# A change to a kernel

A Trainium2 kernel in raw Bass. Each change is traced through the code before it is run; then its result is given, and at the end why.

## The inputs

From the reference program:

~~~python
kernel_name = 'mk_cond_resid_d4_seqx_r8_8ac655'
~~~

The reference program's inputs, by name, type and shape:

~~~text
x: float32 [8, 128, 512]
condB_coeff: float32 [8]
itok_B_0_2: int32 [8]
itok_B_14_62: int32 [8]
itok_B_3_7: int32 [8]
mask_Bx4096x4096_ik1: int32 [8, 512, 512]
L0_cond_W: float32 [512, 512]
L0_cond_b: float32 [512]
L1_cond_W: float32 [512, 512]
L1_cond_lora_A: float32 [5, 512, 32]
L1_cond_lora_B_w: float32 [512, 32]
L2_cond_W: float32 [512, 512]
L2_cond_b: float32 [512]
L2_cond_lora_A: float32 [64, 512, 16]
L2_cond_lora_B: float32 [64, 512, 16]
L3_cond_A: float32 [8, 512, 16]
L3_cond_B: float32 [8, 16, 512]
~~~

## The kernel

This version passes the check below.

~~~python
from contextlib import ExitStack
import concourse.bass as bass
from concourse import mybir
P = 128
F32 = mybir.dt.float32
F32R = mybir.dt.float32r
I32 = mybir.dt.int32
ALU = mybir.AluOpType
ACT = mybir.ActivationFunctionType
def lora_stack_kernel(nc, x, coeff, idx1, idx2, idx3, mask, w0, b0, w1, a1, b1, w2, b2, a2, bm2, a3, bm3, consts, out):
    B, S, D = x.shape
    C = D // P
    NPAIR = B // 2
    R1 = a1.shape[2]
    R2 = a2.shape[2]
    R3 = bm3.shape[2]
    Q = 4
    SCALE1, SCALE2 = 0.5, 2.0
    W2B = 2 * S
    assert S == P and R1 * Q == P and 2 * R2 * Q == P and 2 * R3 * Q == P
    groups = [("x", 0), ("x", 1), ("x1", 0), ("x1", 1)]
    for p in range(NPAIR - 1):
        groups += [("x", 2 * p + 2), ("x1", 2 * p + 2), ("x", 2 * p + 3), ("x1", 2 * p + 3)]
    number = {g: n for n, g in enumerate(groups)}
    low_number = {(layer, p): 3 * p + layer - 1 for p in range(NPAIR) for layer in (1, 2, 3)}
    raws = [("m", 0), ("m", 1), ("w", 1), ("m", 2), ("w", 2)] + [("m", b) for b in range(3, B)]
    RAW = 4
    raw_number = {g: n for n, g in enumerate(raws)}
    with ExitStack() as ctx:
        def sb(name, shape, dt=F32):
            return ctx.enter_context(nc.sbuf_tensor(name, shape, dt))
        def ps(name, shape):
            return ctx.enter_context(nc.psum_tensor(name, shape, F32))
        def sem(name):
            return ctx.enter_context(nc.semaphore(name))
        ident = sb("ident", [P, P])[:, :]
        pairmask = sb("pairmask", [P, W2B])[:, :]
        idx_sb = sb("idx_sb", [1, 3 * B], I32)
        coeff_sb = sb("coeff_sb", [P, B])
        coeff2 = sb("coeff2", [P, B])
        ncoeff = sb("ncoeff", [P, B])
        xsum = sb("xsum", [P, B])
        b0_sb = sb("b0_sb", [P, D])
        b2_sb = sb("b2_sb", [P, C])
        junk = sb("junk", [P, D], mybir.dt.bfloat16)
        raw = [sb(f"raw{i}", [P, C, D]) for i in range(RAW)]
        x_in = [sb(f"x_in{i}", [P, 2, D]) for i in range(2)]
        a1_in = sb("a1_in", [P, C, 4, R1])
        a2_in = sb("a2_in", [P, C, 4, R2])
        b3_in = sb("b3_in", [P, C, 4, R3])
        b1_in = sb("b1_in", [P, D])
        rows_in = sb("rows_in", [P, 2, 2, D])
        w0t = sb("w0t", [P, C, D])
        w1t = [sb(f"w1t_{s}", [P, C, D], F32R) for s in ("hi", "lo")]
        w2t = [sb(f"w2t_{s}", [P, C, D], F32R) for s in ("hi", "lo")]
        e_hi_sb = [sb(f"e_hi{i}", [P, C, D], F32R) for i in range(2)]
        e_sum_sb = [sb(f"e_sum{i}", [P, C, D]) for i in range(2)]
        e_lo_sb = [sb(f"e_lo{i}", [P, C, D], F32R) for i in range(2)]
        xt = [[sb(f"xt{i}_{s}", [P, C, S], F32R) for s in ("hi", "lo")] for i in range(2)]
        x1_sb = [sb(f"x1_{i}", [P, D]) for i in range(2)]
        x1t = [sb(f"x1t_{s}", [P, C, W2B], F32R) for s in ("hi", "lo")]
        x2t = [sb(f"x2t_{s}", [P, C, W2B], F32R) for s in ("hi", "lo")]
        x3t_whole = sb("x3t_whole", [P, C, W2B])
        x3t = [sb(f"x3t_{s}", [P, C, W2B], F32R) for s in ("hi", "lo")]
        a1_st = sb("a1_st", [P, C, 2, Q, R1], F32R)
        a2_st = sb("a2_st", [P, C, Q, 2 * R2], F32R)
        b3_st = sb("b3_st", [P, C, Q, 2 * R3], F32R)
        b1_st = sb("b1_st", [P, D], F32R)
        b2_st = sb("b2_st", [P, D], F32R)
        a3_st = sb("a3_st", [P, D], F32R)
        low_sb = sb("low_sb", [P, W2B], F32R)
        out_sb = [sb(f"out_sb{i}", [P, D]) for i in range(2)]
        ps_a = [ps(f"ps_a{i}", [P, D]) for i in range(2)]
        ps_t = [ps(f"ps_t{i}", [P, C, P]) for i in range(2)]
        ps_l = [ps(f"ps_l{i}", [P, D])[:, 0:W2B] for i in range(2)]
        ps_low = ps("ps_low", [P, D])
        ps_o = ps("ps_o", [P, D])
        ident_in = sem("ident_in")
        pairmask_in = sem("pairmask_in")
        coeff_in = sem("coeff_in")
        bias_in = sem("bias_in")
        idx_in = sem("idx_in")
        w0_in = [sem(f"w0_in{h}") for h in range(2)]
        raw_in = [[sem(f"raw{i}_in{h}") for h in range(2)] for i in range(RAW)]
        x_arrived = [sem(f"x_arrived{i}") for i in range(2)]
        b1_arrived = sem("b1_arrived")
        rows_spread = [sem(f"rows_spread{p}") for p in range(NPAIR)]
        picked_a1 = [sem(f"picked_a1_{p}") for p in range(NPAIR)]
        picked = [sem(f"picked{p}") for p in range(NPAIR)]
        w0_ready = [sem(f"w0_ready{h}") for h in range(2)]
        diag_added = {k: sem(f"diag{k}_added") for k in (1, 2)}
        w_hi = {k: sem(f"w{k}_hi") for k in (1, 2)}
        w_lo = {k: [sem(f"w{k}_lo_dve"), sem(f"w{k}_lo_pool")] for k in (1, 2)}
        x3_kept = sem("x3_kept")
        coeff_ready = sem("coeff_ready")
        row_hi = {g: sem(f"{g}_rows_hi") for g in ("b1", "b2", "a3")}
        row_done = {g: sem(f"{g}_rows_done") for g in ("b1", "b2", "a3")}
        a1_hi = sem("a1_hi")
        a2_hi = sem("a2_hi")
        b3_hi = sem("b3_hi")
        a1_done = sem("a1_done")
        a2_done = sem("a2_done")
        b3_done = sem("b3_done")
        xsum_done = sem("xsum_done")
        tr_ready = sem("tr_ready")
        tr_hi = sem("tr_hi")
        tr_done = sem("tr_done")
        e_sum = sem("e_sum")
        e_hi = sem("e_hi")
        e_lo = [sem("e_lo_dve"), sem("e_lo_pool")]
        a_ready = sem("a_ready")
        x1_done = sem("x1_done")
        low_ready = sem("low_ready")
        low_hi = sem("low_hi")
        low_done = sem("low_done")
        l_ready = sem("l_ready")
        l_hi = sem("l_hi")
        l_done = sem("l_done")
        o_ready = sem("o_ready")
        o_done = sem("o_done")
        out_sent = [sem(f"out_sent{i}") for i in range(2)]
        block = ctx.enter_context(nc.Block())
        @block.sync
        def _(sp):
            def load_half(dst, src, h, arrived):
                part = slice(2 * h, 2 * h + 2)
                sp.dma_start(dst[:, part, :], src.rearrange("(c p) n -> p c n", p=P)[:, part, :]).then_inc(arrived, 16)
            def load_raw(kind, n, halves=(0, 1)):
                i = raw_number[kind, n]
                if i >= RAW:
                    was, m = raws[i - RAW]
                    if was == "m":
                        sp.wait_ge(e_sum, 2 * m + 2)
                    else:
                        sp.wait_ge(w_lo[m][0], C // 2)
                        sp.wait_ge(w_lo[m][1], C // 2)
                if kind == "w":
                    src, dst = {1: w1, 2: w2}[n], raw[i % RAW][:, :, :]
                else:
                    src, dst = mask[n], raw[i % RAW][:, :, :].bitcast(I32)
                for h in halves:
                    load_half(dst, src, h, raw_in[i % RAW][h])
            def load_x(p):
                if p >= 2:
                    sp.wait_ge(tr_ready, number["x", 2 * p - 3] + 1)
                    sp.wait_ge(xsum_done, 2 * p - 2)
                sp.dma_start(x_in[p % 2][:, :, :],
                             x[2 * p:2 * p + 2].rearrange("b s d -> s b d")).then_inc(x_arrived[p % 2], 16)
            def index(k, b, n):
                return sp.value_load(idx_sb[0:1, k * B + b:k * B + b + 1], min_val=0, max_val=n - 1)
            def pick_a1(p):
                if p >= 2:
                    sp.wait_ge(a1_done, 2 * p - 2)
                for b in (2 * p, 2 * p + 1):
                    i1 = index(0, b, a1.shape[0])
                    sp.dma_start(a1_in[:, :, b % 4, :],
                                 a1[bass.ds(i1, 1)].rearrange("l (c p) r -> p (l c) r", p=P)).then_inc(picked_a1[p], 16)
            def pick(p):
                if p >= 2:
                    sp.wait_ge(a2_done, p - 1)
                    sp.wait_ge(b3_done, p - 1)
                    sp.wait_ge(row_done["b2"], p - 1)
                    sp.wait_ge(row_done["a3"], p - 1)
                for b in (2 * p, 2 * p + 1):
                    i2 = index(1, b, a2.shape[0])
                    sp.dma_start(a2_in[:, :, b % 4, :],
                                 a2[bass.ds(i2, 1)].rearrange("l (c p) r -> p (l c) r", p=P)).then_inc(picked[p], 16)
                    sp.dma_start(rows_in[R2 * (b % 2):R2 * (b % 2) + R2, p % 2, 0, :],
                                 bm2[bass.ds(i2, 1)].rearrange("l r o -> (l r) o")).then_inc(picked[p], 16)
                    i3 = index(2, b, a3.shape[0])
                    sp.dma_start(rows_in[R3 * (b % 2):R3 * (b % 2) + R3, p % 2, 1, :],
                                 a3[bass.ds(i3, 1)].rearrange("l r o -> (l r) o")).then_inc(picked[p], 16)
                    sp.dma_start(b3_in[:, :, b % 4, :],
                                 bm3[bass.ds(i3, 1)].rearrange("l (c p) r -> p (l c) r", p=P)).then_inc(picked[p], 16)
            def spread(p):
                sp.wait_ge(picked[p], 16 * 8)
                for g in range(1, Q):
                    sp.dma_start(rows_in[g * R1:(g + 1) * R1, p % 2, :, :], rows_in[0:R1, p % 2, :, :])\
                      .then_inc(rows_spread[p], 16)
            sp.dma_start(ident, consts[:, 0:P]).then_inc(ident_in, 16)
            for h in range(2):
                load_half(w0t, w0, h, w0_in[h])
                load_raw("m", 0, (h,))
                if h == 0:
                    load_x(0)
            for k, src in enumerate((idx1, idx2, idx3)):
                sp.dma_start(idx_sb[0:1, k * B:(k + 1) * B], src.rearrange("(a n) -> a n", a=1)).then_inc(idx_in, 16)
            load_raw("m", 1)
            load_raw("w", 1)
            sp.wait_ge(idx_in, 48)
            pick_a1(0)
            for g in range(Q):
                sp.dma_start(b1_in[g * R1:(g + 1) * R1, :], b1).then_inc(b1_arrived, 16)
            load_x(1)
            load_raw("m", 2)
            load_raw("w", 2)
            pick(0)
            load_raw("m", 3)
            spread(0)
            for p in range(NPAIR):
                if p + 2 < NPAIR:
                    load_x(p + 2)
                    load_raw("m", 2 * p + 4)
                    load_raw("m", 2 * p + 5)
                if p + 1 < NPAIR:
                    pick_a1(p + 1)
                    pick(p + 1)
                    spread(p + 1)
                for b in (2 * p, 2 * p + 1):
                    sp.wait_ge(o_done, b + 1)
                    sp.dma_start(out[b], out_sb[b % 2][:, :]).then_inc(out_sent[b % 2], 16)
            for i in range(2):
                sp.wait_ge(out_sent[i], 16 * NPAIR)
        @block.gpsimd
        def _(pool):
            def w_rest(k, w):
                for c in range(C // 2, C):
                    pool.wait_ge(w_hi[k], c + 1)
                    nc.gpsimd.tensor_tensor(w[1][:, c, :], raw[raw_number["w", k] % RAW][:, c, :],
                                            w[0][:, c, :].bitcast(F32), ALU.subtract).then_inc(w_lo[k][1], 1)
            def e_rest(b):
                pool.wait_ge(e_hi, 2 * b + 2)
                part = slice(C // 2, C)
                nc.gpsimd.tensor_tensor(e_lo_sb[b % 2][:, part, :], e_sum_sb[b % 2][:, part, :],
                                        e_hi_sb[b % 2][:, part, :].bitcast(F32), ALU.subtract).then_inc(e_lo[1], 1)
            def b3_rest(p):
                pool.wait_ge(b3_hi, p + 1)
                src = b3_in[:, :, p % 2 * 2:p % 2 * 2 + 2, :].rearrange("p c b r -> p c (b r)")
                nc.gpsimd.tensor_tensor(b3_st[:, :, Q - 1, :], src, b3_st[:, :, 0, :].bitcast(F32),
                                        ALU.subtract).then_inc(b3_done, 1)
            def diagonal(k):
                i = raw_number["w", k]
                for c in range(C):
                    if c % 2 == 0:
                        pool.wait_ge(raw_in[i % RAW][c // 2], 16 * (i // RAW + 1))
                    d = raw[i % RAW][:, c, c * P:(c + 1) * P]
                    nc.gpsimd.tensor_tensor(d, d, ident, ALU.add).then_inc(diag_added[k], 1)
            pool.dma_start(coeff_sb[:, :], coeff.partition_broadcast(P)).then_inc(coeff_in, 16)
            pool.wait_ge(raw_in[raw_number["m", 0]][0], 16)
            pool.dma_start(pairmask, consts[:, P:P + W2B]).then_inc(pairmask_in, 16)
            pool.dma_start(b0_sb[:, :], b0.partition_broadcast(P)).then_inc(bias_in, 16)
            pool.dma_start(b2_sb[:, :], b2.rearrange("(c p) -> p c", p=P),
                           allow_slow_non_contiguous=True).then_inc(bias_in, 16)
            e_rest(0)
            diagonal(1)
            e_rest(1)
            w_rest(1, w1t)
            e_rest(2)
            w_rest(2, w2t)
            for p in range(NPAIR - 1):
                e_rest(2 * p + 3)
                b3_rest(p)
                if 2 * p + 4 < B:
                    e_rest(2 * p + 4)
            b3_rest(NPAIR - 1)
        @block.tensor
        def _(pe):
            def group(g, src):
                n = number[g]
                if n >= 2:
                    pe.wait_ge(tr_done, n - 1)
                for c in range(C):
                    last = pe.transpose(ps_t[n % 2][:, c, :], src[:, c * P:(c + 1) * P], ident)
                last.then_inc(tr_ready, 1)
            def x_turn(b):
                pe.wait_ge(x_arrived[b // 2 % 2], 16 * (b // 4 + 1))
                group(("x", b), x_in[b // 2 % 2][:, b % 2, :])
            def x1_turn(b):
                pe.wait_ge(x1_done, b + 1)
                group(("x1", b), x1_sb[b % 2])
            def keep_busy(n):
                for _ in range(n):
                    pe.matmul(ps_o[:, 0:P], ident, ident, is_transpose=True, start=True, stop=True)
            def natural(b, fill=None):
                pe.wait_ge(tr_done, number["x", b] + 1)
                if b >= 2:
                    pe.wait_ge(x1_done, b - 1)
                if b % 2 == 0 and b >= 4:
                    pe.wait_ge(o_done, b - 2)
                xh, xl = xt[b % 2]
                eh, el = e_hi_sb[b % 2], e_lo_sb[b % 2]
                for c in range(C):
                    if c % 2 == 0:
                        pe.wait_ge(e_hi, 2 * b + c // 2 + 1)
                    pe.matmul(ps_a[b % 2][:, :], xh[:, c, :], eh[:, c, :], start=(c == 0), stop=False)
                    pe.matmul(ps_a[b % 2][:, :], xl[:, c, :], eh[:, c, :], start=False, stop=False)
                if fill:
                    fill()
                for c in range(C):
                    if c % 2 == 0:
                        pe.wait_ge(e_lo[c // 2], b + 1)
                    last = pe.matmul(ps_a[b % 2][:, :], xh[:, c, :], el[:, c, :], start=False, stop=(c == C - 1))
                last.then_inc(a_ready, 1)
            def low(layer, p, src, stack):
                n = low_number[layer, p]
                if n:
                    pe.wait_ge(low_done, n)
                if layer == 1:
                    for b in range(2):
                        if b == 1:
                            pe.wait_ge(tr_done, number["x1", 2 * p + 1] + 1)
                        for c in range(C):
                            for s in range(2):
                                last = pe.matmul(ps_low[:, b * S:(b + 1) * S], stack[:, c, b, :, :],
                                                 src[s][:, c, b * S:b * S + S],
                                                 start=(c == 0 and s == 0), stop=(c == C - 1 and s == 1))
                else:
                    for c in range(C):
                        pe.wait_ge(l_done, 8 * p + 4 * (layer - 2) + c + 1)
                        for s in range(2):
                            last = pe.matmul(ps_low[:, 0:W2B], stack[:, c, :, :], src[s][:, c, :],
                                             start=(c == 0 and s == 0), stop=(c == C - 1 and s == 1))
                last.then_inc(low_ready, 1)
            def turned(layer, p, src, w, second, fill):
                for o in range(C):
                    if (layer == 1) == (o >= 2):
                        pe.wait_ge(l_done, 8 * p + o - 1 + 4 * (layer - 1))
                    elif p or layer == 2:
                        pe.wait_ge(x3_kept, C * p + o - 1)
                    cols = slice(o * P, (o + 1) * P)
                    for c in range(C):
                        pe.matmul(ps_l[o % 2], w[0][:, c, cols], src[0][:, c, :], start=(c == 0), stop=False)
                        pe.matmul(ps_l[o % 2], w[0][:, c, cols], src[1][:, c, :], start=False, stop=False)
                        pe.matmul(ps_l[o % 2], w[1][:, c, cols], src[0][:, c, :], start=False, stop=False)
                    if o == 0:
                        pe.wait_ge(low_done, low_number[layer, p] + 1)
                        if layer == 1:
                            pe.wait_ge(row_done["b1"], 1)
                        else:
                            pe.wait_ge(row_done["b2"], p + 1)
                    pe.matmul(ps_l[o % 2], second[:, cols], low_sb[:, :], start=False, stop=True)\
                        .then_inc(l_ready, 1)
                    fill(o)
            def layer1(p):
                def fill(o):
                    if o == 0 and p + 1 < NPAIR:
                        x_turn(2 * p + 2)
                pe.wait_ge(tr_done, number["x1", 2 * p] + 1)
                pe.wait_ge(a1_done, 2 * p + 2)
                low(1, p, x1t, a1_st)
                if p == 0:
                    for part in w_lo[1]:
                        pe.wait_ge(part, C // 2)
                turned(1, p, x1t, w1t, b1_st, fill)
            def layer2(p):
                def fill(o):
                    if o == 0 and p + 1 < NPAIR:
                        x1_turn(2 * p + 2)
                    if o == 1 and p + 1 < NPAIR:
                        x_turn(2 * p + 3)
                pe.wait_ge(a2_done, p + 1)
                low(2, p, x2t, a2_st)
                if p == 0:
                    for part in w_lo[2]:
                        pe.wait_ge(part, C // 2)
                turned(2, p, x2t, w2t, b2_st, fill)
            def layer3(p):
                pe.wait_ge(b3_done, p + 1)
                low(3, p, x3t, b3_st)
                banks = (ps_o, ps_a[0])
                if p:
                    pe.wait_ge(o_done, 2 * p)
                pe.wait_ge(x1_done, min(2 * p + 3, B))
                for b in range(2):
                    for c in range(C):
                        if b == 0:
                            pe.wait_ge(x3_kept, C * p + c + 1)
                        pe.matmul(banks[b][:, c * P:(c + 1) * P], x3t_whole[:, c, b * S:(b + 1) * S], ident,
                                  is_transpose=True, start=(c == 0), stop=False, skip_group_check=True)
                if p + 1 < NPAIR:
                    x1_turn(2 * p + 3)
                pe.wait_ge(low_done, low_number[3, p] + 1)
                pe.wait_ge(row_done["a3"], p + 1)
                for b in range(2):
                    pe.matmul(banks[b][:, :], low_sb[:, b * S:(b + 1) * S], a3_st[:, :], start=False, stop=True,
                              skip_group_check=True).then_inc(o_ready, 1)
            pe.wait_ge(ident_in, 16)
            keep_busy(20)
            x_turn(0)
            x_turn(1)
            keep_busy(8)
            natural(0)
            natural(1, lambda: x1_turn(0))
            keep_busy(6)
            x1_turn(1)
            for p in range(NPAIR):
                layer1(p)
                if p + 1 < NPAIR:
                    natural(2 * p + 2)
                layer2(p)
                if p + 1 < NPAIR:
                    natural(2 * p + 3)
                layer3(p)
        @block.scalar
        def _(act):
            def round_group(g, dst):
                act.wait_ge(tr_ready, number[g] + 1)
                act.activation(dst, ps_t[number[g] % 2][:, :, :], ACT.Copy).then_inc(tr_hi, 1)
            def x_sum(b):
                act.wait_ge(x_arrived[b // 2 % 2], 16 * (b // 4 + 1))
                act.wait_ge(coeff_ready, 2)
                if b:
                    act.wait_ge(xsum_done, b)
                act.activation(junk[:, :], x_in[b // 2 % 2][:, b % 2, :], ACT.Copy, scale=ncoeff[:, b:b + 1],
                               accum_out=xsum[:, b:b + 1]).then_inc(xsum_done, 1)
            def x_round(b):
                if b >= 2:
                    act.wait_ge(a_ready, b - 1)
                round_group(("x", b), xt[b % 2][0][:, :, :])
            def e_round(b, h):
                act.wait_ge(e_sum, 2 * b + h + 1)
                if b >= 2:
                    act.wait_ge(a_ready, b - 1)
                part = slice(2 * h, 2 * h + 2)
                act.activation(e_hi_sb[b % 2][:, part, :], e_sum_sb[b % 2][:, part, :], ACT.Copy).then_inc(e_hi, 1)
            def x1_round(b):
                round_group(("x1", b), x1t[0][:, :, (b % 2) * S:(b % 2 + 1) * S])
            def rows_round(g, p, dst, src, scale):
                if p:
                    act.wait_ge(*{"b2": (l_ready, 8 * p), "a3": (o_ready, 2 * p)}[g])
                act.activation(dst[:, :], src, ACT.Copy, scale=scale).then_inc(row_hi[g], 1)
            def block_round(layer, p, o):
                act.wait_ge(l_ready, 8 * p + 4 * (layer - 1) + o + 1)
                if layer == 1:
                    act.activation(x2t[0][:, o, :], ps_l[o % 2], ACT.Copy).then_inc(l_hi, 1)
                else:
                    if p and o == 0:
                        act.wait_ge(o_ready, 2 * p)
                    act.activation(x3t_whole[:, o, :], ps_l[o % 2], ACT.Identity, bias=b2_sb[:, o:o + 1])\
                       .then_inc(x3_kept, 1)
                    act.wait_ge(x3_kept, C * p + o + 1)
                    act.activation(x3t[0][:, o, :], x3t_whole[:, o, :], ACT.Copy).then_inc(l_hi, 1)
            def outs(p):
                for b in range(2):
                    act.wait_ge(o_ready, 2 * p + b + 1)
                    if p:
                        act.wait_ge(out_sent[b], 16 * p)
                    act.activation(out_sb[b][:, :], (ps_o, ps_a[0])[b][:, :], ACT.Copy).then_inc(o_done, 1)
            def pair_of(t, p):
                return t[:, :, p % 2 * 2:p % 2 * 2 + 2, :].rearrange("p c b r -> p c (b r)")
            def b2_round(p):
                act.wait_ge(rows_spread[p], 16 * 3)
                rows_round("b2", p, b2_st, rows_in[:, p % 2, 0, :], SCALE2)
            def a3_round(p):
                act.wait_ge(rows_spread[p], 16 * 3)
                rows_round("a3", p, a3_st, rows_in[:, p % 2, 1, :], 1.0)
            def a1_stack(p):
                act.wait_ge(picked_a1[p], 16 * 2)
                if p:
                    act.wait_ge(low_ready, low_number[1, p - 1] + 1)
                for b in range(2):
                    act.activation(a1_st[:, :, b, 0:Q - 1, :],
                                   a1_in[:, :, p % 2 * 2 + b, :].unsqueeze(2).broadcast_to([P, C, Q - 1, R1]),
                                   ACT.Copy).then_inc(a1_hi, 1)
            def a2_stack(p):
                act.wait_ge(picked[p], 16 * 8)
                if p:
                    act.wait_ge(low_ready, low_number[2, p - 1] + 1)
                act.activation(a2_st[:, :, 0:Q - 1, :],
                               pair_of(a2_in, p).unsqueeze(2).broadcast_to([P, C, Q - 1, 2 * R2]),
                               ACT.Copy).then_inc(a2_hi, 1)
            def b3_stack(p):
                act.wait_ge(picked[p], 16 * 8)
                if p:
                    act.wait_ge(low_ready, low_number[3, p - 1] + 1)
                act.activation(b3_st[:, :, 0:Q - 1, :],
                               pair_of(b3_in, p).unsqueeze(2).broadcast_to([P, C, Q - 1, 2 * R3]),
                               ACT.Copy).then_inc(b3_hi, 1)
            def w_round(k, w, blocks):
                for c in blocks:
                    act.wait_ge(diag_added[k], c + 1)
                    act.activation(w[0][:, c, :], raw[raw_number["w", k] % RAW][:, c, :], ACT.Copy)\
                       .then_inc(w_hi[k], 1)
            e_round(0, 0)
            x_round(0)
            x_round(1)
            e_round(0, 1)
            x_sum(0)
            e_round(1, 0)
            e_round(1, 1)
            x_sum(1)
            w_round(1, w1t, (0, 1))
            a1_stack(0)
            x1_round(0)
            w_round(1, w1t, (2, 3))
            act.wait_ge(b1_arrived, 16 * Q)
            rows_round("b1", 0, b1_st, b1_in[:, :], SCALE1)
            x1_round(1)
            act.wait_ge(bias_in, 32)
            e_round(2, 0)
            block_round(1, 0, 0)
            x_round(2)
            e_round(2, 1)
            block_round(1, 0, 1)
            w_round(2, w2t, (0,))
            block_round(1, 0, 2)
            w_round(2, w2t, (1, 2))
            block_round(1, 0, 3)
            w_round(2, w2t, (3,))
            a2_stack(0)
            x_sum(2)
            b2_round(0)
            e_round(3, 0)
            a1_stack(1)
            block_round(2, 0, 0)
            x1_round(2)
            block_round(2, 0, 1)
            e_round(3, 1)
            x_round(3)
            b3_stack(0)
            block_round(2, 0, 2)
            a3_round(0)
            block_round(2, 0, 3)
            x_sum(3)
            e_round(4, 0)
            a2_stack(1)
            b2_round(1)
            x1_round(3)
            outs(0)
            e_round(4, 1)
            for p in range(1, NPAIR):
                more = p + 1 < NPAIR
                block_round(1, p, 0)
                if more:
                    x_round(2 * p + 2)
                block_round(1, p, 1)
                b3_stack(p)
                if more:
                    e_round(2 * p + 3, 0)
                block_round(1, p, 2)
                a3_round(p)
                block_round(1, p, 3)
                if more:
                    e_round(2 * p + 3, 1)
                    x_sum(2 * p + 2)
                    a1_stack(p + 1)
                block_round(2, p, 0)
                if more:
                    x1_round(2 * p + 2)
                block_round(2, p, 1)
                if more:
                    x_round(2 * p + 3)
                if 2 * p + 4 < B:
                    e_round(2 * p + 4, 0)
                block_round(2, p, 2)
                block_round(2, p, 3)
                if more:
                    x_sum(2 * p + 3)
                if 2 * p + 4 < B:
                    e_round(2 * p + 4, 1)
                if more:
                    a2_stack(p + 1)
                    b2_round(p + 1)
                    x1_round(2 * p + 3)
                outs(p)
        @block.vector
        def _(dve):
            def rest_group(g, dst, hi):
                dve.wait_ge(tr_hi, number[g] + 1)
                dve.tensor_tensor(dst, ps_t[number[g] % 2][:, :, :], hi.bitcast(F32), ALU.subtract)\
                   .then_inc(tr_done, 1)
            def x_rest(b):
                rest_group(("x", b), xt[b % 2][1][:, :, :], xt[b % 2][0][:, :, :])
            def w0_diagonal(h):
                dve.wait_ge(w0_in[h], 16)
                for c in (2 * h, 2 * h + 1):
                    d = w0t[:, c, c * P:(c + 1) * P]
                    dve.tensor_tensor(d, d, ident, ALU.add).then_inc(w0_ready[h], 1)
                dve.wait_ge(w0_ready[h], 2)
            def e_build(b, h):
                if b == 0:
                    w0_diagonal(h)
                i = raw_number["m", b]
                dve.wait_ge(raw_in[i % RAW][h], 16 * (i // RAW + 1))
                part = slice(2 * h, 2 * h + 2)
                if b >= 2:
                    dve.wait_ge(e_lo[h], b - 1)
                dve.scalar_tensor_tensor(e_sum_sb[b % 2][:, part, :], raw[i % RAW][:, part, :].bitcast(I32),
                                         coeff2[:, b:b + 1], w0t[:, part, :], ALU.mult, ALU.add).then_inc(e_sum, 1)
            def e_rest(b):
                dve.wait_ge(e_hi, 2 * b + 1)
                part = slice(0, C // 2)
                dve.tensor_tensor(e_lo_sb[b % 2][:, part, :], e_sum_sb[b % 2][:, part, :],
                                  e_hi_sb[b % 2][:, part, :].bitcast(F32), ALU.subtract).then_inc(e_lo[0], 1)
            def x1_take(b):
                dve.wait_ge(a_ready, b + 1)
                dve.wait_ge(xsum_done, b + 1)
                if b >= 2:
                    dve.wait_ge(tr_ready, number["x1", b - 2] + 1)
                dve.scalar_tensor_tensor(x1_sb[b % 2][:, :], ps_a[b % 2][:, :], xsum[:, b:b + 1], b0_sb[:, :],
                                         ALU.add, ALU.add).then_inc(x1_done, 1)
            def x1_rest(b):
                cols = slice((b % 2) * S, (b % 2 + 1) * S)
                rest_group(("x1", b), x1t[1][:, :, cols], x1t[0][:, :, cols])
            def third_rows(g, p, t, src, scale):
                dve.wait_ge(row_hi[g], p + 1)
                part = t[2 * R1:3 * R1, :]
                dve.scalar_tensor_tensor(part, src[2 * R1:3 * R1], scale, part.bitcast(F32), ALU.mult, ALU.subtract)\
                   .then_inc(row_done[g], 1)
            def low_take(layer, p):
                n = low_number[layer, p]
                dve.wait_ge(low_ready, n + 1)
                rows = slice(R1, 2 * R1)
                if layer == 1:
                    dve.tensor_copy(low_sb[:, :], ps_low[:, 0:W2B]).then_inc(low_hi, 1)
                    dve.wait_ge(low_hi, n + 1)
                    dve.tensor_tensor(low_sb[rows, :], ps_low[rows, 0:W2B], low_sb[rows, :].bitcast(F32),
                                      ALU.subtract).then_inc(low_done, 1)
                    return
                if n == 1:
                    dve.wait_ge(pairmask_in, 16)
                dve.tensor_tensor(low_sb[:, :], ps_low[:, 0:W2B], pairmask, ALU.mult).then_inc(low_hi, 1)
                dve.wait_ge(low_hi, n + 1)
                for b in range(2):
                    cols = slice(b * S, (b + 1) * S)
                    last = dve.scalar_tensor_tensor(low_sb[rows, cols], ps_low[rows, cols],
                                                    pairmask[rows, b * S:b * S + 1], low_sb[rows, cols].bitcast(F32),
                                                    ALU.mult, ALU.subtract)
                last.then_inc(low_done, 1)
            def block_rest(layer, p, o):
                dve.wait_ge(l_hi, 8 * p + 4 * (layer - 1) + o + 1)
                if layer == 1:
                    dve.tensor_tensor(x2t[1][:, o, :], ps_l[o % 2], x2t[0][:, o, :].bitcast(F32),
                                      ALU.subtract).then_inc(l_done, 1)
                else:
                    dve.tensor_tensor(x3t[1][:, o, :], x3t_whole[:, o, :], x3t[0][:, o, :].bitcast(F32),
                                      ALU.subtract).then_inc(l_done, 1)
            def w_rest(k, w):
                for c in range(C // 2):
                    dve.wait_ge(w_hi[k], c + 1)
                    dve.tensor_tensor(w[1][:, c, :], raw[raw_number["w", k] % RAW][:, c, :],
                                      w[0][:, c, :].bitcast(F32), ALU.subtract).then_inc(w_lo[k][0], 1)
            def diagonal(k):
                i = raw_number["w", k]
                for c in range(C):
                    if c % 2 == 0:
                        dve.wait_ge(raw_in[i % RAW][c // 2], 16 * (i // RAW + 1))
                    d = raw[i % RAW][:, c, c * P:(c + 1) * P]
                    dve.tensor_tensor(d, d, ident, ALU.add).then_inc(diag_added[k], 1)
            def a1_rest(p):
                for b in range(2):
                    dve.wait_ge(a1_hi, 2 * p + b + 1)
                    dve.tensor_tensor(a1_st[:, :, b, Q - 1, :], a1_in[:, :, p % 2 * 2 + b, :],
                                      a1_st[:, :, b, 0, :].bitcast(F32), ALU.subtract).then_inc(a1_done, 1)
            def a2_rest(p):
                dve.wait_ge(a2_hi, p + 1)
                src = a2_in[:, :, p % 2 * 2:p % 2 * 2 + 2, :].rearrange("p c b r -> p c (b r)")
                dve.tensor_tensor(a2_st[:, :, Q - 1, :], src, a2_st[:, :, 0, :].bitcast(F32),
                                  ALU.subtract).then_inc(a2_done, 1)
            def b2_rest(p):
                third_rows("b2", p, b2_st, rows_in[:, p % 2, 0, :], SCALE2)
            def a3_rest(p):
                third_rows("a3", p, a3_st, rows_in[:, p % 2, 1, :], 1.0)
            dve.wait_ge(coeff_in, 16)
            dve.tensor_scalar(ncoeff[:, :], coeff_sb[:, :], -1.0, None, ALU.mult).then_inc(coeff_ready, 1)
            dve.tensor_scalar(coeff2[:, :], coeff_sb[:, :], 2.0, None, ALU.mult).then_inc(coeff_ready, 1)
            dve.wait_ge(coeff_ready, 2)
            dve.wait_ge(ident_in, 16)
            e_build(0, 0)
            x_rest(0)
            x_rest(1)
            e_build(0, 1)
            e_build(1, 0)
            e_rest(0)
            e_build(1, 1)
            e_rest(1)
            dve.wait_ge(bias_in, 32)
            x1_take(0)
            w_rest(1, w1t)
            a1_rest(0)
            x1_rest(0)
            x1_take(1)
            third_rows("b1", 0, b1_st, b1_in, SCALE1)
            x1_rest(1)
            e_build(2, 0)
            low_take(1, 0)
            e_build(2, 1)
            block_rest(1, 0, 0)
            x_rest(2)
            block_rest(1, 0, 1)
            diagonal(2)
            block_rest(1, 0, 2)
            e_rest(2)
            block_rest(1, 0, 3)
            a2_rest(0)
            w_rest(2, w2t)
            e_build(3, 0)
            x1_take(2)
            b2_rest(0)
            low_take(2, 0)
            a1_rest(1)
            block_rest(2, 0, 0)
            x1_rest(2)
            e_build(3, 1)
            block_rest(2, 0, 1)
            x_rest(3)
            e_rest(3)
            block_rest(2, 0, 2)
            a3_rest(0)
            block_rest(2, 0, 3)
            e_build(4, 0)
            x1_take(3)
            low_take(3, 0)
            a2_rest(1)
            b2_rest(1)
            x1_rest(3)
            e_build(4, 1)
            for p in range(1, NPAIR):
                more = p + 1 < NPAIR
                low_take(1, p)
                if p == 1:
                    e_rest(4)
                elif more:
                    e_build(2 * p + 3, 0)
                block_rest(1, p, 0)
                if more:
                    x_rest(2 * p + 2)
                block_rest(1, p, 1)
                if p == 1:
                    e_build(5, 0)
                if more:
                    e_build(2 * p + 3, 1)
                block_rest(1, p, 2)
                block_rest(1, p, 3)
                a3_rest(p)
                if more:
                    e_rest(2 * p + 3)
                    x1_take(2 * p + 2)
                low_take(2, p)
                if more:
                    a1_rest(p + 1)
                block_rest(2, p, 0)
                if more:
                    x1_rest(2 * p + 2)
                if 2 * p + 4 < B:
                    e_build(2 * p + 4, 0)
                block_rest(2, p, 1)
                if more:
                    x_rest(2 * p + 3)
                block_rest(2, p, 2)
                if 2 * p + 4 < B:
                    e_build(2 * p + 4, 1)
                block_rest(2, p, 3)
                if 2 * p + 4 < B:
                    e_rest(2 * p + 4)
                if more:
                    x1_take(2 * p + 3)
                low_take(3, p)
                if more:
                    a2_rest(p + 1)
                    b2_rest(p + 1)
                    x1_rest(2 * p + 3)
_INS = ["x", "condB_coeff", "itok_B_0_2", "itok_B_14_62", "itok_B_3_7", "mask_Bx4096x4096_ik1",
        "L0_cond_W", "L0_cond_b", "L1_cond_W", "L1_cond_lora_A", "L1_cond_lora_B_w",
        "L2_cond_W", "L2_cond_b", "L2_cond_lora_A", "L2_cond_lora_B", "L3_cond_A", "L3_cond_B"]
def kernel(**inputs):
    import numpy as _np
    import concourse.bacc as _bacc
    from concourse import mybir as _mybir
    from concourse.bass_utils import run_bass_kernel_spmd as _run
    nc = _bacc.Bacc("TRN2", target_bir_lowering=False, num_devices=1)
    arrays, args = {}, []
    turned = {"L0_cond_W", "L1_cond_W", "L1_cond_lora_B_w", "L2_cond_W", "L2_cond_lora_B", "L3_cond_A", "L3_cond_B"}
    for name in _INS:
        a = _np.asarray(inputs[name])
        a = _np.ascontiguousarray(a.swapaxes(-1, -2) if name in turned else a)
        arrays[f"in_{name}_dram"] = a
        args.append(nc.dram_tensor(f"in_{name}_dram", a.shape, _mybir.dt.from_np(a.dtype), kind="ExternalInput").ap())
    rows, half = _np.arange(128) // 16 % 2, _np.arange(256) // 128
    consts = _np.concatenate([_np.eye(128, dtype=_np.float32),
                              (rows[:, None] == half[None, :]).astype(_np.float32)], axis=1)
    arrays["consts_dram"] = _np.ascontiguousarray(consts)
    args.append(nc.dram_tensor("consts_dram", consts.shape, _mybir.dt.float32, kind="ExternalInput").ap())
    args.append(nc.dram_tensor("out_dram", (8, 128, 512), _mybir.dt.float32, kind="ExternalOutput").ap())
    lora_stack_kernel(nc, *args)
    r = _run(nc, [arrays], core_ids=[0])
    return r.results[0]["out_dram"]
~~~

## The check

Each version is built for the chip and then run in the instruction-level simulator with its race detector on. The run must end, and the outputs must be finite and agree with the reference within bounds. A version can fail by a data race, a semaphore race, a deadlock, NaN or inf, wrong values, a read of memory that it has not written, or a refusal by the build. The simulator fills memory that was never written with NaN and refuses most reads of bytes that still belong to an earlier tile.

## Change 1, to the kernel above

~~~diff
--- before.py
+++ after.py
@@ -198,12 +198,13 @@
             load_raw("m", 3)
             spread(0)
             for p in range(NPAIR):
+                if p + 1 < NPAIR:
+                    pick_a1(p + 1)
                 if p + 2 < NPAIR:
                     load_x(p + 2)
                     load_raw("m", 2 * p + 4)
                     load_raw("m", 2 * p + 5)
                 if p + 1 < NPAIR:
-                    pick_a1(p + 1)
                     pick(p + 1)
                     spread(p + 1)
                 for b in (2 * p, 2 * p + 1):
@@ -501,12 +502,12 @@
             x_sum(2)
             b2_round(0)
             e_round(3, 0)
-            a1_stack(1)
             block_round(2, 0, 0)
             x1_round(2)
             block_round(2, 0, 1)
             e_round(3, 1)
             x_round(3)
+            a1_stack(1)
             b3_stack(0)
             block_round(2, 0, 2)
             a3_round(0)
@@ -684,16 +685,16 @@
             block_rest(1, 0, 3)
             a2_rest(0)
             w_rest(2, w2t)
+            b2_rest(0)
+            x1_take(2)
+            low_take(2, 0)
             e_build(3, 0)
-            x1_take(2)
-            b2_rest(0)
-            low_take(2, 0)
-            a1_rest(1)
             block_rest(2, 0, 0)
             x1_rest(2)
             e_build(3, 1)
             block_rest(2, 0, 1)
             x_rest(3)
+            a1_rest(1)
             e_rest(3)
             block_rest(2, 0, 2)
             a3_rest(0)
@@ -702,8 +703,8 @@
             x1_take(3)
             low_take(3, 0)
             a2_rest(1)
+            x1_rest(3)
             b2_rest(1)
-            x1_rest(3)
             e_build(4, 1)
             for p in range(1, NPAIR):
                 more = p + 1 < NPAIR
@@ -722,13 +723,12 @@
                     e_build(2 * p + 3, 1)
                 block_rest(1, p, 2)
                 block_rest(1, p, 3)
-                a3_rest(p)
-                if more:
-                    e_rest(2 * p + 3)
+                if more:
                     x1_take(2 * p + 2)
                 low_take(2, p)
-                if more:
-                    a1_rest(p + 1)
+                a3_rest(p)
+                if more:
+                    e_rest(2 * p + 3)
                 block_rest(2, p, 0)
                 if more:
                     x1_rest(2 * p + 2)
@@ -737,19 +737,19 @@
                 block_rest(2, p, 1)
                 if more:
                     x_rest(2 * p + 3)
+                    a1_rest(p + 1)
                 block_rest(2, p, 2)
                 if 2 * p + 4 < B:
                     e_build(2 * p + 4, 1)
                 block_rest(2, p, 3)
-                if 2 * p + 4 < B:
-                    e_rest(2 * p + 4)
                 if more:
                     x1_take(2 * p + 3)
                 low_take(3, p)
                 if more:
                     a2_rest(p + 1)
+                    x1_rest(2 * p + 3)
                     b2_rest(p + 1)
-                    x1_rest(2 * p + 3)
+                    e_rest(2 * p + 4)
 _INS = ["x", "condB_coeff", "itok_B_0_2", "itok_B_14_62", "itok_B_3_7", "mask_Bx4096x4096_ik1",
         "L0_cond_W", "L0_cond_b", "L1_cond_W", "L1_cond_lora_A", "L1_cond_lora_B_w",
         "L2_cond_W", "L2_cond_b", "L2_cond_lora_A", "L2_cond_lora_B", "L3_cond_A", "L3_cond_B"]
~~~

### Trace

1. Hunks in diff order.
 - SP loop: `pick_a1(p + 1)` goes ahead of `load_x`/`load_raw` (a1_in, picked_a1, a1_done).
 - ACT prologue: `a1_stack(1)` moves after `x_round(3)` (a1_st, a1_hi).
 - DVE prologue: `b2_rest(0)`, `x1_take(2)`, `low_take(2, 0)` precede `e_build(3, 0)`; `a1_rest(1)` follows `x_rest(3)`.
 - DVE prologue end: `x1_rest(3)` before `b2_rest(1)`.
 - DVE loop, middle: `a3_rest(p)` and `e_rest(2p+3)` follow `low_take(2, p)`; `a1_rest(p + 1)` follows `x_rest(2p+3)`.
 - DVE loop, end: `x1_rest` before `b2_rest`; `e_rest(2 * p + 4)` leaves its `if 2 * p + 4 < B` and sits last under `if more:`.

2. SP: does the earlier pick overwrite a live slot or block? p=0 calls pick_a1(1), slots 2 and 3, no wait. p=1 calls pick_a1(2), slots 0 and 1, after `sp.wait_ge(a1_done, 2)`, which a1_rest(0) supplies. p=2 calls pick_a1(3) after a1_done >= 4, supplied by a1_rest(1). Each a1_rest follows its a1_hi waits, so both readers of a slot are finished. No wait here depends on the later loads.

3. ACT and DVE around a1: ACT runs block_round(2,0,1), e_round(3,1), x_round(3), a1_stack(1). x_round(3) needs tr_ready 7, from `x_turn(3)` in fill(1) of layer2(0), reached after x1_turn(2). DVE has issued e_build(3,1), block_rest(2,0,1), x_rest(3) before a1_rest(1) waits a1_hi 3 and 4. a1_stack(1) waits picked_a1[1] >= 32 and low_ready >= 1, both independent of e_rest(3). natural(3) then gets e_lo[0] = 4. layer1(1) wants a1_done 4 later. No cycle.

4. Could low_take(2,0) ahead of e_build(3,0) starve its producer? It waits low_ready 2, from PE low(2,0), which follows natural(2). natural(2) needs e_hi 6 and e_lo 3, from e_build(2), e_rest(2) and Pool e_rest(2), all earlier. low(2,0) needs a2_done 1 and l_done 4, also earlier. b2_rest(0) needs row_hi 1, from b2_round(0), which ACT reaches before e_round(3,0) waits e_sum 7. x1_take(2) needs xsum_done 3, also before that wait. This closes.

5. x1_rest(3) before b2_rest(1): tr_hi 8 comes from x1_round(3), which follows b2_round(1) on ACT and needs tr_ready 8. PE gives that in layer3(0) once x1_done is 4 and tr_done is 6. Neither needs row_done["b2"] = 2. Closed.

6. Middle of the loop, p=1: x1_take(4) needs a_ready 5 from natural(4), fed by e_rest(4) earlier. low_take(2,1) needs low_ready 5, ahead of natural(5) on PE, so e_rest(5) after it is in time. a3_rest(1) needs only row_hi["a3"] 2; its consumer is layer3(1). low_sb is overwritten only after low(2,p), issued behind turned(1,p), completes; the Trainium skill states that matmuls complete in program order.

7. Guard of the last e_rest. The output shape `(8, 128, 512)` goes with B = 8, NPAIR = 4. The loop runs p = 1, 2, 3; `more` is true for p = 1 and 2.
 - p=1: e_rest(6) waits `e_hi >= 13`; e_round(6,0) on ACT supplies it. e_build(7) comes later and needs e_lo[0] >= 6, which is then present.
 - p=2: the former condition 8 < 8 was false, so nothing was emitted. Now e_rest(8) is emitted.
 - p=3: `more` is false.

8. What can e_rest(8) meet? Its first line is `dve.wait_ge(e_hi, 2 * b + 1)`, so e_hi >= 17. The only increment of e_hi is in ACT `e_round`, one per (b, h). Calls cover b = 0..4 in the prologue, then 5 and 6 at p=1, and 7 at p=2; b=8 is barred by `if 2 * p + 4 < B`. The total is 16, so 17 never comes.

9. Consequence: DVE stops at the end of p=2 and never reaches low_take(1,3). PE's turned(1,3) waits `low_done` >= low_number[1,3] + 1 = 10 inside its first block, with 9 present. ACT then waits for l_ready 25, and SP for o_done 7. Nothing clears e_hi.

10. Weighing: the moved reads and writes in steps 2 to 6 keep their waits. The unguarded e_rest(8) is certain on every schedule, and its wait blocks before its read is issued. The forecast is a hang on e_hi at 16 of 17.

Verdict before the run: it deadlocks (chance of passing: 2 in 100).

### Result

The version deadlocked.

~~~text
DeadlockException: Deadlock detected!
simulate(): machine quiescent with 20 timeline(s) still parked — deadlock:
  core 0 I-1395: parked on SemWait { wait: SyncWait { sync_type: semaphore, id: 166, ant_name: Some("low_done"), wait_mode: sem_ge_imm, wait_value: Some(10), wait_reg: None }, receive_overhead_ns: 12 }
  core 0 I-1821: parked on SemWait { wait: SyncWait { sync_type: semaphore, id: 167, ant_name: Some("l_ready"), wait_mode: sem_ge_imm, wait_value: Some(25), wait_reg: None }, receive_overhead_ns: 8 }
  core 0 I-2141: parked on SemWait { wait: SyncWait { sync_type: semaphore, id: 159, ant_name: Some("e_hi"), wait_mode: sem_ge_imm, wait_value: Some(17), wait_reg: None }, receive_overhead_ns: 7 }
[cut]
~~~

## Trying a fix

Steps 7 and 8 found this fault. The parked wait `e_hi` >= 17 is DVE's `e_rest(8)`; `low_done` 10 belongs to PE and `l_ready` 25 to ACT, as in step 9. The message is cut there. The repair restores `2 * p + 4 < B` around that call at its new place.

~~~diff
--- before.py
+++ after.py
@@ -750,4 +750,5 @@
                     x1_rest(2 * p + 3)
                     b2_rest(p + 1)
+                if 2 * p + 4 < B:
                     e_rest(2 * p + 4)
 _INS = ["x", "condB_coeff", "itok_B_0_2", "itok_B_14_62", "itok_B_3_7", "mask_Bx4096x4096_ik1",
~~~

With B = 8 the guard emits only `e_rest(6)` at p = 1. Its `e_hi` 13 comes from ACT's `e_round(6, 0)`, which also waited for `natural(4)`, the last reader of that slot of `e_lo_sb`. `e_build(7, 0)` and `natural(6)` come later, and `e_lo[0]` ends at 8. The other moves keep their waits and close no cycle that is visible. The remaining risk is a fault in p = 3, which the hang hid; it looks small. Chance of passing: 95 in 100.

The patched version passed the check.

The run confirms that the build and the simulator's check accept the change once the guard is back; the patched version was not run on a chip. The patch cures the fault: the call with no producer is gone and no order is added. It keeps the new place of `e_rest(6)` and every other move, so it gives up nothing the change set out to do. No move was tested alone.

## Why change 1 failed

The rule comes from the code: a wait whose value exceeds all the increments that its producers issue never ends. Before the change, `if 2 * p + 4 < B:` stood round both the consumer on the vector engine and its producer `e_round` on ACT, so neither was emitted for batch 8. A chip would stall too (not run); the Trainium skill's page "Debugging Trainium Hangs" names unsatisfiable semaphore waits as a usual cause.

The trace in hindsight. The forecast before the first run was right. Steps 7 and 8 decided it. Of the waits that step 9 predicted, `low_done` 10 and `l_ready` 25 are printed; `o_done` 7 does not show in the printed part of the message. Step 3 traced the moved `a1_rest` for the prologue only; the loop's moved `a1_rest(p + 1)` stands before the hanging call, and the failing run got past it at p = 1 and 2. The patched version passed, so the hang hid no second fault in the pair at p = 3 that the check could find.

To carry over. When a call moves from one guard to another inside a pipelined loop, evaluate both guards at the last trips and compare the call's wait value with the total number of increments its producer issues.
